# A change to a kernel

A Trainium2 kernel in raw Bass. Each change is traced through the code before it is run; then its result is given, and at the end why.

## The inputs

The reference program's inputs, by name, type and shape:

~~~text
x: float32 [3327, 256]
adj: float32 [3327, 3327]
L0_gnn_W: float32 [512, 256]
L0_gnn_a_w: float32 [256]
L0_gnn_a_b: float32 []
L0_gnn_fc_w: float32 [256, 256]
L0_gnn_fc_b: float32 [256]
L0_ffn_router_w: float32 [64, 256]
L0_ffn_w1: float32 [1024, 256]
L0_ffn_b1: float32 [1024]
L0_ffn_w2: float32 [256, 1024]
L0_ffn_b2: float32 [256]
L1_gnn_W_neigh: float32 [256, 256]
L1_gnn_b_neigh: float32 [256]
L1_gnn_W_self: float32 [256, 256]
L1_gnn_b_self: float32 [256]
L1_ffn_Wg: float32 [256, 8]
L1_ffn_bg: float32 [8]
L1_ffn_W1: float32 [8, 256, 1024]
L1_ffn_b1: float32 [8, 1024]
L1_ffn_W2: float32 [8, 512, 256]
L1_ffn_b2: float32 [8, 256]
~~~

## The kernel

This version passes the check below. Parts that the changes do not touch are left out, as marked.

~~~python
# ... lines 1 to 3 stand in the diff
ALU = mybir.AluOpType
ACT = mybir.ActivationFunctionType
AX_X = mybir.AxisListType.X
F32 = mybir.dt.float32
F16 = mybir.dt.float16
BF16 = mybir.dt.bfloat16
I32 = mybir.dt.int32
ds = bass.ds
P = 128
N = 3327
T = -(-N // P)
NP = T * P
D = 256
KD = D // P
EPS = 1e-5
ALPHA = 0.2
FAR = float(2 ** 53)
EDGE_SCALE = float(2 ** 126)
H_SCALE = float(2 ** 11)
P_SCALE = float(2 ** 15)
FULL = float(2 ** 15)
TINY = 1e-18
ROW_BOUND = float(D ** 0.5)
assert T % 2 == 0 and NP - N < P
ROW = D + 2
def wait(eng, sem, value):
    if not (isinstance(value, int) and value <= 0):
        eng.wait_ge(sem, value)
def steps(eng, body, first, last, total, unroll=2):
    assert (last - first) % unroll == 0 and unroll % 2 == 0
    for t in range(first):
        body(t, t % 2)
    with eng.Fori(first, last - unroll + 1, unroll) as i:
        for u in range(unroll):
            body(i + u, (first + u) % 2)
    for t in range(last, total):
        body(t, t % 2)
# ... lines 41 to 54 left out
def settled(eng, passed, *waits):
    for sem, count in waits:
        wait(eng, sem, count)
    eng.sem_inc(passed, 1)
class RowNorm:
    def __init__(self, nc, ctx, make, name, stats):
        sb = lambda n: ctx.enter_context(nc.sbuf_tensor(f"{name}_{n}", [P, T], F32))
# ... lines 62 to 64 left out
        self.chain, self.var_done, self.std_done = (make(f"{name}_{n}") for n in ("chain", "var_done", "std_done"))
    def deviation(self, act):
        act.wait_ge(self.var_done, 1)
        self.nc.scalar.activation(self.std[:, :], self.var[:, :], ACT.Sqrt).then_inc(self.std_done, 1)
    def finish(self, dve):
        v = self.nc.vector
        step = Chain(dve, self.chain)
        even, odd = (lambda n: self.stats[:, :, n]), (lambda n: self.stats[:, :, 3 + n])
        v.tensor_tensor(self.sum[:, :], even(1), odd(1), ALU.add).then_inc(self.chain, 1)
        v.tensor_tensor(self.gap[:, :], even(1), odd(1), ALU.subtract).then_inc(self.chain, 1)
        v.tensor_tensor(self.m2[:, :], even(2), odd(2), ALU.add).then_inc(self.chain, 1)
# ... lines 76 to 79 left out
        v.tensor_scalar(self.var_in[:, :], self.m2[:, :], 1.0 / D, EPS, ALU.mult, ALU.add).then_inc(self.chain, 1)
        step.count = 6
        dve.wait_ge(self.chain, 6)
        v.scalar_tensor_tensor(self.var[:, :], self.gap2[:, :], 0.25, self.var_in[:, :], ALU.mult,
                               ALU.add).then_inc(self.var_done, 1)
        dve.wait_ge(self.std_done, 1)
        step(v.reciprocal(self.rstd[:, :], self.std[:, :]))
    def normalise(self, h, rows, t):
        return self.nc.vector.tensor_scalar(h, rows, self.mean[:, ds(t, 1)], self.rstd[:, ds(t, 1)],
                                            ALU.subtract, ALU.mult)
class Chain:
    def __init__(self, eng, sem):
        self.eng, self.sem, self.count = eng, sem, 0
    def __call__(self, instruction):
        self.count += 1
        instruction.then_inc(self.sem, 1)
        self.eng.wait_ge(self.sem, self.count)
CK = [(c, min(c + 4, T)) for c in range(0, T, 4)]
XG = [(0, 4), (4, 10), (10, 18), (18, T)]
# ... lines 99 to 112 stand in the diff
        probs = [sb(f"probs{u}", [P, NP]) for u in range(2)]
# ... lines 114 to 184 stand in the diff
                        sp.wait_ge(mask_ready, t - 1)
                        sp.dma_start(adjf[u][:, :], adjv[t, :, :]).then_inc(adj_in[u], 16)
                    sp.dma_start(slots[t, :, :, :], blank[:, :].unsqueeze(1).to_broadcast([P, E1, ROW])
                                 ).then_inc(zeroed, 16)
            steps(sp, load, FIRST, LAST, T)
# ... lines 190 to 293 stand in the diff
        def _(dve):
            v = nc.vector
            v.memset(unit[:, :], 1.0).then_inc(unit_set, 1)
            v.memset(big[:, :], FAR).then_inc(pad_set, 1)
            v.memset(blank[:, :], 0.0).then_inc(pad_set, 1)
            for u in range(2):
                v.memset(probs[u][:, N:NP], 0.0).then_inc(pad_set, 1)
            def row_moments(n):
                a, b = XG[n]
                dve.wait_ge(x_in[n], 16)
                for i in range(a, b):
# ... lines 305 to 374 stand in the diff
            def iteration(t, u):
# ... lines 376 to 494 stand in the diff
                                                       (low, G[:, j, 0:D]))):
                        mm = nc.tensor.matmul(acc[u][:, 0:D], left, right, start=(j == 0 and n == 0),
                                              stop=(j == T - 1 and n == 2))
                if g == NG - 1:
                    mm.then_inc(acc_ready, 1)
            def iteration(t, u):
                if live(t):
                    turn(t, u, 0)
                    turn(t, u, 1)
                if live(t - 1):
# ... lines 505 to 540 stand in the diff
F0 = 1024
MF = F0 // P
CH = 2 * P
NCH = NP // CH
AHEAD = 6
E1 = 8
NADJ, NROW, COUNT_AT, TURN_ROWS_AT, ROUTE_AT = 4, 4, 8, 8, 18
F1 = 512
KF = F1 // P
NS = (2 * NP - E1) // P + E1
# ... lines 551 to 558 stand in the diff
        sem = semaphores(nc, ctx)
        X, ident, stats = t["X"], t["ident"], t["stats"]
        norm = RowNorm(nc, ctx, sem, "r0_ln", stats)
        h = sb("r0_h", [P, 2, 2, D])
        hT = [sb(f"r0_hT{u}", [P, KD, CH]) for u in range(4)]
        room = t["W1"][:, :, :, :, :].rearrange("p e k w n -> p (e k w n)")
# ... lines 565 to 575 left out
        G = sb("G", [P, MF, CH])
        Gp = [[sb(f"G_{n}{u}", [P, MF, CH], F16) for n in ("hi", "lo")] for u in range(2)]
        Y, H = t["own"], t["H"]
        spare = H[:, :, :].rearrange("p t n -> p (t n)").bitcast(F32)
        field = lambda n: spare[:, n * T * E0:(n + 1) * T * E0].rearrange("p (t e) -> p t e", t=T)
        unit = sb("unit", [P, P])
# ... lines 582 to 590 left out
        reach, rreach, g_scale = sb("reach", [P, 1]), sb("rreach", [P, 1]), sb("g_scale", [P, 1])
# ... lines 592 to 595 left out
        chosen, earlier = sb("chosen", [P, T, E0], F16), sb("earlier", [P, T, E0], F16)
# ... lines 597 to 600 left out
        ps = lambda n: ctx.enter_context(nc.psum_tensor("c_" + n, [P, 512], F32))
        psT, psH, psY = ([ps(f"{n}{u}") for u in range(2)] for n in ("psT", "psH", "psY"))
        psR = [ps(f"psR{u}") for u in range(2)]
        count_bank = [psR[1], psR[0], psT[0], psT[1]]
        r_in, w1_in, w2_in, c_in = sem("c_r"), sem("c_w1"), sem("c_w2"), sem("c_c")
        h_done, turned, hT_ready, hi_ready, lo_ready = sem("c_h"), sem("c_turned"), sem("c_hT"), sem("c_hi"), sem("c_lo")
        routed, L_taken = sem("c_routed"), sem("c_L")
        unit_set, squared, summed, rooted = sem("c_unit"), sem("c_sq"), sem("c_sum"), sem("c_root")
        scale_chain, w_hi, w_lo = sem("c_scale"), sem("c_whi"), sem("c_wlo")
        hidden, active, G_hi, G_lo = sem("c_hidden"), sem("c_active"), sem("c_Ghi"), sem("c_Glo")
        y_done, y_taken, x_ready, stats_done = sem("c_y"), sem("c_ytaken"), sem("c_x"), sem("c_stats")
# ... lines 612 to 660 left out
        def _(pool):
# ... lines 662 to 664 left out
            def residual(i):
                pool.wait_ge(y_taken, i // 2 + 1)
                nc.gpsimd.tensor_scalar(Y[:, i, :], Y[:, i, :], gate[:, i:i + 1], None, ALU.mult).then_inc(gated, 1)
                pool.wait_ge(gated, i + 1)
                nc.gpsimd.tensor_tensor(X[:, i, :], Y[:, i, :], X[:, i, :], ALU.add).then_inc(x_ready, 1)
# ... lines 670 to 678 left out
        def _(pe):
# ... lines 680 to 747 left out
            def turn_rows(r):
                pe.wait_ge(rows_done, 2 * r + 2)
                wait(pe, rowT_lo, r - 1)
                for k in range(KD):
                    for s in range(2):
                        mm = nc.tensor.transpose(psT[r % 2][:, (2 * k + s) * P:(2 * k + s + 1) * P],
                                                 h[:, r % 2, s, k * P:(k + 1) * P], ident[:, :])
                mm.then_inc(rows_turned, 1)
# ... lines 756 to 799 left out
        def _(act):
# ... lines 801 to 830 left out
            def neighbour_hi(i):
                act.wait_ge(proj_done, i + 1)
                nc.scalar.activation(H[:, i, 0:D], psR[i % 2][:, D:2 * D], ACT.Copy,
                                     scale=1.0 / (ROW_BOUND * H_SCALE)).then_inc(HN_hi, 1)
# ... lines 835 to 842 left out
            def gelu(c, b):
                act.wait_ge(hidden, 4 * c + b + 1)
                wait(act, G_lo, 4 * (c - 1) + b + 1)
                for m in (2 * b, 2 * b + 1):
                    op = nc.scalar.activation(G[:, m, :], psH[b % 2][:, (m % 2) * CH:(m % 2 + 1) * CH], ACT.Gelu,
                                              bias=b1[:, m:m + 1], scale=w1_back[:, :])
# ... lines 849 to 915 left out
            def normalise(q):
                wait(dve, turned, q - 1)
                for s in range(2):
                    norm.normalise(h[:, q % 2, s, :], X[:, 2 * q + s, :], 2 * q + s).then_inc(h_done, 1)
# ... lines 920 to 937 left out
            def row_moments(i):
                dve.wait_ge(x_ready, i + 1)
                v.bn_stats(stats[:, i, :], X[:, i, :]).then_inc(stats_done, 1)
                dve.wait_ge(stats_done, i + 1)
                v.bn_aggr(moments[:, i, :], stats[:, i, :]).then_inc(moments_ready, 1)
# ... lines 943 to 1131 left out
def aggregation_and_experts(nc, t, dram, out):
    with ExitStack() as ctx:
        sb = lambda n, s, d=F32: ctx.enter_context(nc.sbuf_tensor(n, s, d))
        sem = semaphores(nc, ctx)
        X, H, own, ident = t["X"], t["H"], t["own"], t["ident"]
# ... lines 1137 to 1144 left out
        row_stats = [sb(f"row_stats{u}", [P, 6]) for u in range(2)]
# ... lines 1146 to 1149 left out
        hT = sb("hT_r", [P, 2, KD, P])
        places, Wg, bg, descending, region = t["places"], t["Wg"], t["bg"], t["desc1"], t["region"]
        logits, score, rest, place = (sb(n, [P, 2, E1]) for n in ("logits", "score", "rest", "place"))
# ... lines 1153 to 1158 left out
        PS = ctx.enter_context(nc.psum_tensor("PS2", [P, 8, 512], F32))
        acc = [PS[:, u, :] for u in range(2)]
        psT, psC, psR = PS[:, 2, :], PS[:, 3, :], PS[:, 4, :]
        at = [0]
# ... lines 1163 to 1185 left out
        tile_f, expert_f, shift, source_f = (sb(n, [P, NS]) for n in ("tile_f", "expert_f", "shift", "source_f"))
# ... lines 1187 to 1192 left out
        adj_in = t["adj_in"]
        ones_set = sem("d_ones")
        acc_ready, deg_ready, rdeg_ready, out_ready, x_ready = (sem("d_acc"), sem("d_deg"), sem("d_rdeg"), sem("d_out"),
                                                                sem("d_x"))
        stats_done, moments_ready, std_ready, rstd_ready = (sem("d_stats"), sem("d_moments2"), sem("d_std2"),
                                                            sem("d_rstd2"))
        h_ready, h_turned, hT_ready, logits_done = sem("d_h2"), sem("d_h_turned"), sem("d_hT"), sem("d_logits")
# ... lines 1200 to 1205 left out
        x_in = [sem(f"f_x{u}") for u in range(2)]
        stored = [sem(f"f_stored{u}") for u in range(2)]
        lo_ready, taken, place_ready = sem("f_lo"), sem("f_kept"), sem("f_place")
        x_turned, hi_ready, hid_ready, hb_ready, silu_ready, act_ready = (sem("f_xt"), sem("f_xT"), sem("f_h"), sem("f_hb"),
                                                                          sem("f_silu"), sem("f_act"))
        a_turned, actT_ready, y_ready, yw_ready, ys_ready = (sem("f_at"), sem("f_aT"), sem("f_y"), sem("f_yw"), sem("f_ys"))
        weight_waits = sem("f_weight_waits")
        balanced, weighed, bw_ready, store_waits = sem("f_balanced"), sem("f_weighed"), sem("f_bw"), sem("f_store_waits")
        table_chain, total_ready, tables_ready = sem("f_chain"), sem("f_total"), sem("f_tables")
# ... lines 1215 to 1217 left out
        TOTAL = T + 4
# ... lines 1219 to 1228 left out
        def live(i):
            return 0 <= i < T
# ... lines 1231 to 1268 left out
            def deviation(i):
                act.wait_ge(moments_ready, i + 2)
                wait(act, rstd_ready, i // 2)
                nc.scalar.activation(std[:, :], moments[(i // 2) % 2][:, :, 1], ACT.Sqrt, bias=eps[:, :]).then_inc(std_ready, 1)
# ... lines 1273 to 1349 left out
        def _(pe):
# ... lines 1351 to 1363 left out
            def turn_rows(i):
                pe.wait_ge(h_ready, i + 2)
                wait(pe, hT_ready, i // 2)
                for u in range(2):
                    for k in range(KD):
                        mm = nc.tensor.transpose(psT[:, (u * KD + k) * P:(u * KD + k + 1) * P],
                                                 rows[:, row_slot(i), u, 0, k * P:(k + 1) * P], ident[:, :])
                mm.then_inc(h_turned, 1)
# ... lines 1372 to 1418 left out
            def iteration(s, u):
# ... lines 1420 to 1454 left out
        def _(dve):
# ... lines 1456 to 1459 left out
            def residual(i):
                u = i % 2
                dve.wait_ge(acc_ready, i + 1)
                v.tensor_scalar(degree[u][:, :], acc[u][:, D:D + 1], EPS, HN_scale[:, :], ALU.add,
                                ALU.mult).then_inc(deg_ready, 1)
                dve.wait_ge(deg_ready, i + 1)
                v.reciprocal(rdegree[u][:, :], degree[u][:, :]).then_inc(rdeg_ready, 1)
                dve.wait_ge(rdeg_ready, i + 1)
                v.scalar_tensor_tensor(own[:, i, :], acc[u][:, 0:D], rdegree[u][:, :], own[:, i, :], ALU.mult,
                                       ALU.add).then_inc(out_ready, 1)
                dve.wait_ge(out_ready, i + 1)
                v.scalar_tensor_tensor(X[:, i, :], own[:, i, :], 0.0, X[:, i, :], ALU.max, ALU.add).then_inc(x_ready, 1)
# ... lines 1472 to 1480 left out
            def normalise(i):
                m = moments[(i // 2) % 2]
                dve.wait_ge(std_ready, i // 2 + 1)
                v.reciprocal(rstd[:, :], std[:, :]).then_inc(rstd_ready, 1)
                dve.wait_ge(rstd_ready, i // 2 + 1)
                wait(dve, scattered[row_slot(i)], 64 * (i // 2 // NROW))
                for u in range(2):
                    v.tensor_scalar(rows[:, row_slot(i), u, 0, 0:D], X[:, i + u, :], m[:, u, 0:1], rstd[:, u:u + 1],
                                    ALU.subtract, ALU.mult).then_inc(h_ready, 1)
                v.tensor_copy(rows[:, row_slot(i), :, :, D], places[:, i:i + 2, :]).then_inc(token_ready, 1)
            def two_best(i):
                at = i * 5
# ... lines 1493 to 1572 left out
            def iteration(s, u):
# ... lines 1574 to 1621 left out
        def _(pool):
            def load(i):
                if live(i):
                    wait(pool, acc_ready, i - NADJ + 1 if i >= 2 * NADJ else 0)
                    pool.dma_start(adjh[i % NADJ][:, :], adjv[i, :, :]).then_inc(adj_in[i % NADJ], 16)
# ... lines 1627 to 1647 left out
            def store(s, u):
                settled(pool, store_waits, (bw_ready, s + 1), (yw_ready, s + 1))
                nc.gpsimd.tensor_tensor(ys[u][:, :], yw[u][:, :], bw[u][:, :], ALU.add).then_inc(ys_ready, 1)
                settled(pool, store_waits, (ys_ready, s + 1), (place_ready, s + 1))
                if not isinstance(s, int) or s > 0:
                    settled(pool, store_waits, (stored[1 - u], 8 * (s + u)))
                pool.indirect_dma_start(out=out, in_=ys[u][:, :], in_offset=None,
                                        out_offset=bass.IndirectOffsetOnAxis(ap=place_i[u][:, 0:1], axis=0),
                                        compute_op=ALU.add).then_inc(stored[u], 16)
# ... lines 1657 to 1660 left out
def gnn_program(nc, dram, out):
    with ExitStack() as ctx:
        sb = lambda n, s, d=F32: ctx.enter_context(nc.sbuf_tensor(n, s, d))
        t = {"X": sb("X", [P, T, D]), "ident": sb("ident", [P, P]), "stats": sb("stats", [P, T, 6])}
# ... lines 1665 to 1675 left out
        t["adj_in"] = [ctx.enter_context(nc.semaphore(f"adjT_in{u}")) for u in range(NADJ)]
# ... lines 1677 to 1684 left out
def kernel(**inputs):
    import numpy as np
    import concourse.bacc as bacc
    from concourse.bass_utils import run_bass_kernel_spmd
    a = {k: np.asarray(v) for k, v in inputs.items()}
    full = lambda v, shape: np.ascontiguousarray(np.broadcast_to(v, shape))
    flip = lambda v: np.ascontiguousarray(v.T)
    adj = np.pad(a["adj"], ((0, NP - N), (0, NP - N)))
# ... lines 1693 to 1698 stand in the diff
        "ab": full(a["L0_gnn_a_b"].reshape(1, 1), (P, 1)),
        "ident": np.eye(P, dtype=np.float32),
        "fcw": np.ascontiguousarray(a["L0_gnn_fc_w"]),
        "fcb": full(a["L0_gnn_fc_b"], (P, D)),
        "rwT": flip(a["L0_ffn_router_w"]),
        "order0": full(np.arange(E0, 0, -1, dtype=np.float32) / (2 * E0), (P, E0)),
        "tri": np.triu(np.ones((P, P), np.float16), 1),
        "ones": np.ones((P, P), np.float16),
# ... lines 1707 to 1732 left out
    dram = {k: nc.dram_tensor(k + "_dram", v.shape, mybir.dt.from_np(v.dtype), kind="ExternalInput").ap()
            for k, v in arrays.items()}
# ... lines 1735 to 1739 left out
~~~

## The check

Each version is built for the chip and then run in the instruction-level simulator with its race detector on. The run must end, and the outputs must be finite and agree with the reference within bounds. A version can fail by a data race, a semaphore race, a deadlock, NaN or inf, wrong values, a read of memory that it has not written, or a refusal by the build. The simulator fills memory that was never written with NaN and refuses most reads of bytes that still belong to an earlier tile.

## Change 1, to the kernel above

~~~diff
--- before.py
+++ after.py
@@ -1,3 +1,4 @@
+import math
 from contextlib import ExitStack
 import concourse.bass as bass
 from concourse import mybir
@@ -99,14 +100,17 @@
 TG = [(0, 8), (8, 16), (16, 24), (24, T)]
 NG = len(TG)
 NPAIR = T // 2
+LOG_P_SCALE = 15 * math.log(2.0)
+def wide(ap, shape):
+    return ap.unsqueeze(2).to_broadcast(shape)
 def attention(nc, t, dram):
     with ExitStack() as ctx:
         sb = lambda n, s, d=F32: ctx.enter_context(nc.sbuf_tensor(n, s, d))
         sem = semaphores(nc, ctx)
         X, ident, stats = t["X"], t["ident"], t["stats"]
         G = sb("G", [P, T, 2 * D], F16)
-        S1 = sb("S1", [P, T])
         S2row = sb("S2row", [P, NP])
+        S2low = sb("S2low", [P, NP])
         adjf = [sb(f"adjf{u}", [P, NP]) for u in range(2)]
         bias = [sb(f"maskbias{u}", [P, NP], BF16) for u in range(2)]
         score = [sb(f"score{u}", [P, NP]) for u in range(2)]
@@ -114,71 +118,66 @@
         PT = sb("PT", [P, 4, NP], F16)
         PThi = [PT[:, 2 * u, :] for u in range(2)]
         PTlo = [PT[:, 2 * u + 1, :] for u in range(2)]
-        hT_flat = PT[:, :, :].rearrange("p q n -> p (q n)").bitcast(F32)
-        fcwx = sb("fcwx", [P, KD, D + 2])
-        fcw = sb("fcw", [P, KD, D])
-        WT = sb("WT", [P, KD, 2 * D])
+        xT = PT[:, :, :].rearrange("p q n -> p (q n)").bitcast(F32).rearrange("p (t k n) -> p t k n", t=T, k=KD)
+        WT = score[1][:, 0:KD * 2 * D].rearrange("p (k n) -> p k n", k=KD)
+        fcw = score[1][:, KD * 2 * D:KD * 3 * D].rearrange("p (k n) -> p k n", k=KD)
+        raw = sb("raw", [P, 8 * P])
+        fcwx = raw[:, 0:KD * (D + 2)].rearrange("p (k n) -> p k n", k=KD)
+        unit = raw[:, 8 * P - P:8 * P]
         aw = sb("aw", [P, KD])
-        ab = sb("ab", [P, 1])
-        U2b = sb("U2b", [P, KD, P])
-        unit = sb("unit", [P, P])
+        ab, ab_low = sb("ab", [P, 1]), sb("ab_low", [P, 1])
         fsq, fnorm, ffloor, frecip, g_scale, g_back = (sb(n, [P, 1]) for n in ("fsq", "fnorm", "ffloor", "frecip",
                                                                                "g_scale", "g_back"))
-        hbuf = sb("hbuf", [P, 8, D])
-        big = sb("big", [P, 1])
+        row_gain = sb("row_gain", [P, T])
+        S12 = sb("S12", [P, T, 2])
+        S1low = sb("S1low", [P, T])
+        big, spent = sb("big", [P, 1]), sb("spent", [P, 1])
         small = lambda n: [sb(f"{n}{u}", [P, 1]) for u in range(2)]
-        rowmax, shifted, leaky, straight, sloped, total = (small(n) for n in ("rowmax", "shifted", "leaky", "straight",
-                                                                              "sloped", "total"))
-        rtotal = sb("rtotal", [P, T])
-        rscale = sb("rscale", [P, T])
+        rowmax, shift_by, total, rtotal, rscale = (small(n) for n in ("rowmax", "shift_by", "total", "rtotal", "rscale"))
+        attended = [sb(f"attended{u}", [P, D]) for u in range(2)]
         blank = sb("blank", [P, ROW])
         lsum, lmean, lgap, lgap2, lm2, lvar_in, lvar, lstd, lrstd = (sb(f"ln0_{n}", [P, T]) for n in (
             "sum", "mean", "gap", "gap2", "m2", "var_in", "var", "std", "rstd"))
         PS = ctx.enter_context(nc.psum_tensor("PS", [P, 8, 512], F32))
-        psT = [PS[:, 2 * g:2 * g + 2, :].rearrange("p b n -> p (b n)") for g in range(2)]
-        acc = [PS[:, 4 + u, :] for u in range(2)]
-        psG = [PS[:, 2 + 2 * q:4 + 2 * q, :] for q in range(2)]
+        psT = [PS[:, 2 * g:2 * g + 2, :].rearrange("p b n -> p (b n)") for g in range(3)]
+        acc = [PS[:, 6 + u, :] for u in range(2)]
+        psG = [PS[:, b:b + 2, :] for b in (2, 4, 0)]
         psR = [PS[:, 6 + q, :] for q in range(2)]
+        psU, psM = PS[:, 0, :], PS[:, 1, :]
         x_in = [sem(f"x_in{n}") for n in range(len(XG))]
-        ident_in, u_in, fcw_in = sem("a_ident"), sem("a_uin"), sem("a_fcw")
-        x_stats, var_done, std_done = sem("a_xstats"), sem("a_var"), sem("a_std")
-        h_done, h_turned, hT_ready = sem("a_h"), sem("a_turned"), sem("a_hT")
-        u_done, u_copied, row_done, row_copied = sem("a_u"), sem("a_ucp"), sem("a_row"), sem("a_rowcp")
+        xT_in = [sem(f"xT_in{n}") for n in range(len(XG))]
+        ident_in, u_in, fcw_in, ab_in = sem("a_ident"), sem("a_uin"), sem("a_fcw"), sem("a_ab")
+        x_stats, var_done, std_done, gained = sem("a_xstats"), sem("a_var"), sem("a_std"), sem("a_gain")
+        u_done, u_copied, mean_done, centred = sem("a_u"), sem("a_ucp"), sem("a_mean"), sem("a_centred")
+        row_done, row_copied = sem("a_row"), sem("a_rowcp")
         ln_chain = [sem(f"a_chain{n}") for n in range(len(XG))]
-        g_done, g_hi, g_lo, fcb_added = sem("a_g"), sem("a_ghi"), sem("a_glo"), sem("a_fcb")
-        unit_set, f_squared, f_summed, f_rooted, f_chain = (sem("a_unit"), sem("a_fsq"), sem("a_fsum"), sem("a_froot"),
-                                                            sem("a_fchain"))
+        g_done, g_hi, g_lo, s_ready, fcb_added = sem("a_g"), sem("a_ghi"), sem("a_glo"), sem("a_s"), sem("a_fcb")
+        s_low, unit_set, f_squared, f_summed, f_rooted, f_chain = (sem("a_slow"), sem("a_unit"), sem("a_fsq"),
+                                                                   sem("a_fsum"), sem("a_froot"), sem("a_fchain"))
         zeroed, spare_in, pad_set, mask_waits = sem("b_zeroed"), sem("b_spare"), sem("b_pad"), sem("b_mask_waits")
         adj_in = [sem(f"adj_in{u}") for u in range(2)]
-        mask_ready, masked_ready, small_ready, shift_ready = sem("b_mask"), sem("b_masked"), sem("b_small"), sem("b_shift")
-        straight_ready, sloped_ready = sem("b_straight"), sem("b_sloped")
+        mask_ready, leaky_ready, masked_ready, shift_ready = sem("b_mask"), sem("b_leaky"), sem("b_masked"), sem("b_shift")
         probs_ready, turned, hi_ready, lo_ready = sem("b_probs"), sem("b_turned"), sem("b_hi"), sem("b_lo")
-        acc_ready, scale_ready, x_ready, stats_done = sem("b_acc"), sem("b_scale"), sem("b_x"), sem("b_stats")
+        pool_hi, pool_lo, exp_waits, add_waits = sem("b_pool_hi"), sem("b_pool_lo"), sem("b_exp_waits"), sem("b_add_waits")
+        inverted, acc_ready, scale_ready, weighed = sem("b_inverted"), sem("b_acc"), sem("b_scale"), sem("b_weighed")
+        x_ready, stats_done = sem("b_x"), sem("b_stats")
         block = ctx.enter_context(nc.Block())
         adjv = dram["adj"].rearrange("(t p) j -> t p j", p=P)
         slots = dram["slot_rows"].rearrange("(t s p) d -> t p s d", p=P, s=E1)
-        FIRST, LAST, TOTAL = 4, T - 4, T + 2
+        FIRST, LAST, TOTAL = 4, T - 4, T + 3
         def live(t):
             return not isinstance(t, int) or 0 <= t < T
-        def hT(c, k):
-            a, b = CK[c]
-            at = a * KD * P + k * (b - a) * P
-            return hT_flat[:, at:at + (b - a) * P]
-        def hT_tile(i, k):
-            c = i // 4
-            return hT(c, k)[:, (i - CK[c][0]) * P:(i - CK[c][0] + 1) * P]
         @block.sync
         def _(sp):
             for n, (a, b) in enumerate(XG):
+                sp.dma_start(xT[:, a:b, :, :], dram["xT"][:, a:b, :, :]).then_inc(xT_in[n], 16)
                 sp.dma_start(X[:, a:b, :], dram["x"][:, a:b, :]).then_inc(x_in[n], 16)
-            for n in range(len(XG)):
-                sp.wait_ge(x_in[n], 16)
-            sp.wait_ge(fcw_in, 16)
             for u in range(2):
                 sp.dma_start(adjf[u][:, :], adjv[u, :, :]).then_inc(adj_in[u], 16)
             sp.wait_ge(pad_set, 4)
             sp.dma_start(blank[:, D:D + 1], dram["spare"]).then_inc(spare_in, 16)
             sp.wait_ge(spare_in, 16)
+            sp.wait_ge(adj_in[1], 16)
             def load(t, u):
                 if live(t):
                     if not isinstance(t, int) or t > 1:
@@ -190,104 +189,117 @@
             sp.wait_ge(zeroed, 16 * T)
         @block.gpsimd
         def _(pool):
+            pool.wait_ge(adj_in[1], 16)
             for a, b in XG:
-                pool.wait_ge(h_done, b)
+                pool.wait_ge(x_stats, b)
                 fcb = dram["fcb"].unsqueeze(1).to_broadcast([P, b - a, D])
                 pool.dma_start(X[:, a:b, :], fcb, accum_op=ALU.add).then_inc(fcb_added, 16)
-            pool.wait_ge(fcb_added, 16 * len(XG))
+            def shift(t, u):
+                settled(pool, add_waits, (masked_ready, t + 1))
+                nc.gpsimd.tensor_scalar(shift_by[u][:, :], rowmax[u][:, :], -1.0, LOG_P_SCALE,
+                                        ALU.mult, ALU.add).then_inc(shift_ready, 1)
+            def split(t, u, g):
+                a, b = TG[g]
+                settled(pool, add_waits, (hi_ready, NG * t + g + 1))
+                nc.gpsimd.tensor_copy(PThi[u][:, a * P:b * P], raw[:, :]).then_inc(pool_hi, 1)
+                settled(pool, add_waits, (pool_hi, t + 1))
+                nc.gpsimd.tensor_tensor(PTlo[u][:, a * P:b * P], raw[:, :], PThi[u][:, a * P:b * P],
+                                        ALU.subtract).then_inc(pool_lo, 1)
+            def residual(t, u):
+                if isinstance(t, int) and t == 0:
+                    pool.wait_ge(fcb_added, 16 * len(XG))
+                settled(pool, add_waits, (weighed, t + 1))
+                nc.gpsimd.tensor_tensor(X[:, t, :], X[:, t, :], attended[u][:, :], ALU.add).then_inc(x_ready, 1)
+            def iteration(t, u):
+                if live(t + 2):
+                    shift(t + 2, u)
+                if live(t):
+                    split(t, u, 2)
+                if live(t - 2):
+                    residual(t - 2, u)
+            shift(0, 0)
+            shift(1, 1)
+            steps(pool, iteration, FIRST, LAST, TOTAL)
         @block.scalar
         def _(act):
-            act.dma_start(ident[:, :], dram["ident"]).then_inc(ident_in, 16)
             act.dma_start(WT[:, :, :], dram["WT"].rearrange("(k p) n -> p k n", p=P)).then_inc(u_in, 16)
             act.dma_start(aw[:, :], dram["aw"]).then_inc(u_in, 16)
-            act.dma_start(ab[:, :], dram["ab"]).then_inc(u_in, 16)
             act.dma_start(fcw[:, :, :], dram["fcw"].rearrange("(k p) n -> p k n", p=P)).then_inc(fcw_in, 16)
+            act.dma_start(ident[:, :], dram["ident"]).then_inc(ident_in, 16)
+            act.dma_start(ab[:, :], dram["ab"]).then_inc(ab_in, 16)
             def deviation(n):
                 a, b = XG[n]
                 act.wait_ge(var_done, n + 1)
                 nc.scalar.activation(lstd[:, a:b], lvar[:, a:b], ACT.Sqrt).then_inc(std_done, 1)
-            def hT_back(c):
-                a, b = CK[c]
-                act.wait_ge(h_turned, c + 1)
-                nc.scalar.copy(hT_flat[:, a * KD * P:b * KD * P], psT[0][:, 0:(b - a) * KD * P]).then_inc(hT_ready, 1)
             def row_back(c):
                 a, b = CK[c]
                 act.wait_ge(row_done, c + 1)
-                nc.scalar.copy(S2row[:, a * P:b * P], psR[c % 2][:, 0:(b - a) * P]).then_inc(row_copied, 1)
-            def G_hi(q):
-                act.wait_ge(g_done, q + 1)
-                if q == 0:
-                    act.wait_ge(f_chain, 4)
-                nc.scalar.activation(G[:, 2 * q:2 * q + 2, 0:D], psG[q % 2][:, :, 0:D], ACT.Copy,
-                                     scale=g_scale[:, :]).then_inc(g_hi, 1)
+                nc.scalar.activation(S2row[:, a * P:b * P], psR[c % 2][:, 0:(b - a) * P], ACT.Identity,
+                                     bias=ab[:, :]).then_inc(row_copied, 1)
+                nc.scalar.activation(S2low[:, a * P:b * P], psR[c % 2][:, 0:(b - a) * P], ACT.Identity,
+                                     bias=ab_low[:, :], scale=ALPHA).then_inc(row_copied, 1)
+            def G_hi(i):
+                act.wait_ge(s_ready, i // 2 + 1)
+                nc.scalar.activation(G[:, i, 0:D], psG[(i // 2) % 3][:, i % 2, 0:D], ACT.Copy,
+                                     scale=row_gain[:, i:i + 1]).then_inc(g_hi, 1)
             def hi(t, u, g):
                 a, b = TG[g]
                 act.wait_ge(turned, NG * t + g + 1)
                 if g == 0:
                     wait(act, acc_ready, t - 1)
-                nc.scalar.activation(PThi[u][:, a * P:b * P], psT[g % 2][:, 0:(b - a) * P], ACT.Copy,
-                                     scale=P_SCALE).then_inc(hi_ready, 1)
+                if g == 2:
+                    settled(act, exp_waits, (pool_lo, t))
+                    nc.scalar.copy(raw[:, :], psT[g % 3][:, 0:(b - a) * P]).then_inc(hi_ready, 1)
+                    return
+                nc.scalar.copy(PThi[u][:, a * P:b * P], psT[g % 3][:, 0:(b - a) * P]).then_inc(hi_ready, 1)
             def no_edge(t, u):
                 act.wait_ge(adj_in[u], 8 * (t - u) + 16)
                 wait(act, masked_ready, t - 1)
                 nc.scalar.activation(bias[u][:, 0:N], adjf[u][:, 0:N], ACT.Relu, bias=big[:, :],
                                      scale=-EDGE_SCALE).then_inc(mask_ready, 1)
-            def straight_exp(t, u):
-                act.wait_ge(shift_ready, 2 * t + 2)
-                wait(act, turned, NG * (t - 1))
-                nc.scalar.activation(probs[u][:, 0:N], score[u][:, 0:N], ACT.Exp,
-                                     bias=straight[u][:, :]).then_inc(straight_ready, 1)
-            def sloped_exp(t, u):
-                act.wait_ge(straight_ready, t + 1)
-                nc.scalar.activation(score[u][:, 0:N], score[u][:, 0:N], ACT.Exp, bias=sloped[u][:, :],
-                                     scale=ALPHA).then_inc(sloped_ready, 1)
+            def exponent(t, u):
+                settled(act, exp_waits, (shift_ready, t + 1), (turned, NG * (t - 1)), (inverted, t - 1))
+                nc.scalar.activation(probs[u][:, 0:N], score[u][:, 0:N], ACT.Exp, bias=shift_by[u][:, :],
+                                     accum_out=total[u][:, :]).then_inc(probs_ready, 1)
+            def weigh(t, u):
+                settled(act, exp_waits, (acc_ready, t + 1), (scale_ready, t + 1), (x_ready, t - 1))
+                nc.scalar.activation(attended[u][:, :], acc[u][:, 0:D], ACT.Copy,
+                                     scale=rscale[u][:, :]).then_inc(weighed, 1)
             def iteration(t, u):
-                if live(t + 1):
-                    straight_exp(t + 1, 1 - u)
                 if live(t):
                     hi(t, u, 0)
+                if live(t + 1):
+                    exponent(t + 1, 1 - u)
+                if live(t - 2):
+                    weigh(t - 2, u)
+                if live(t):
                     hi(t, u, 1)
-                if live(t + 1):
-                    sloped_exp(t + 1, 1 - u)
-                if live(t):
                     hi(t, u, 2)
                     hi(t, u, 3)
                 if live(t + 3):
                     no_edge(t + 3, 1 - u)
             deviation(0)
-            deviation(1)
-            hT_back(0)
-            deviation(2)
-            hT_back(1)
-            row_back(0)
-            deviation(3)
-            hT_back(2)
-            row_back(1)
             act.wait_ge(fcw_in, 16)
             nc.scalar.activation(probs[0][:, 0:KD * D], fcw[:, :, :].rearrange("p k d -> p (k d)"), ACT.Square,
                                  accum_out=fsq[:, :]).then_inc(f_squared, 1)
-            hT_back(3)
-            row_back(2)
             act.wait_ge(f_summed, 1)
-            nc.scalar.activation(fnorm[:, :], psG[0][:, 0, 0:1], ACT.Sqrt).then_inc(f_rooted, 1)
+            nc.scalar.activation(fnorm[:, :], psR[0][:, 0:1], ACT.Sqrt).then_inc(f_rooted, 1)
+            act.wait_ge(ab_in, 16)
             act.wait_ge(pad_set, 4)
+            for n, (a, b) in enumerate(XG):
+                if n > 0:
+                    deviation(n)
+                if n == len(XG) - 1:
+                    nc.scalar.activation(spent[:, :], big[:, :], ACT.Exp, scale=-1.0).then_inc(exp_waits, 1)
+                for i in range(a, b):
+                    G_hi(i)
+                    if i % 4 == 3 and i >= 7:
+                        row_back((i - 7) // 4)
+            for c in range((T - 8) // 4 + 1, len(CK)):
+                row_back(c)
             no_edge(0, 0)
-            hT_back(4)
-            row_back(3)
-            hT_back(5)
-            row_back(4)
-            hT_back(6)
-            row_back(5)
-            row_back(6)
-            G_hi(0)
-            G_hi(1)
             no_edge(1, 1)
-            straight_exp(0, 0)
-            G_hi(2)
-            G_hi(3)
-            sloped_exp(0, 0)
-            for q in range(4, NPAIR):
-                G_hi(q)
+            exponent(0, 0)
             no_edge(2, 0)
             steps(act, iteration, FIRST, LAST, TOTAL)
         @block.vector
@@ -305,70 +317,49 @@
                     v.bn_stats(stats[:, i, :], X[:, i, :]).then_inc(x_stats, 1)
                 even, odd = (lambda m: stats[:, a:b, m]), (lambda m: stats[:, a:b, 3 + m])
                 dve.wait_ge(x_stats, b)
-                v.tensor_tensor(lsum[:, a:b], even(1), odd(1), ALU.add).then_inc(ln_chain[n], 1)
                 v.tensor_tensor(lgap[:, a:b], even(1), odd(1), ALU.subtract).then_inc(ln_chain[n], 1)
                 v.tensor_tensor(lm2[:, a:b], even(2), odd(2), ALU.add).then_inc(ln_chain[n], 1)
-                dve.wait_ge(ln_chain[n], 3)
-                v.tensor_scalar(lmean[:, a:b], lsum[:, a:b], 0.5, None, ALU.mult).then_inc(ln_chain[n], 1)
+                dve.wait_ge(ln_chain[n], 2)
                 v.tensor_tensor(lgap2[:, a:b], lgap[:, a:b], lgap[:, a:b], ALU.mult).then_inc(ln_chain[n], 1)
                 v.tensor_scalar(lvar_in[:, a:b], lm2[:, a:b], 1.0 / D, EPS, ALU.mult, ALU.add).then_inc(ln_chain[n], 1)
-                dve.wait_ge(ln_chain[n], 6)
+                dve.wait_ge(ln_chain[n], 4)
                 v.scalar_tensor_tensor(lvar[:, a:b], lgap2[:, a:b], 0.25, lvar_in[:, a:b], ALU.mult,
                                        ALU.add).then_inc(var_done, 1)
-            def inverse(n):
+            def gains(n):
                 a, b = XG[n]
                 dve.wait_ge(std_done, n + 1)
                 v.reciprocal(lrstd[:, a:b], lstd[:, a:b]).then_inc(ln_chain[n], 1)
-                dve.wait_ge(ln_chain[n], 7)
-            def normalise(n):
-                for i in range(*XG[n]):
-                    wait(dve, h_turned, (i - 8) // 4 + 1 if i >= 8 else 0)
-                    v.tensor_scalar(hbuf[:, i % 8, :], X[:, i, :], lmean[:, i:i + 1], lrstd[:, i:i + 1],
-                                    ALU.subtract, ALU.mult).then_inc(h_done, 1)
-            def G_lo(q):
-                dve.wait_ge(g_hi, q + 1)
-                v.scalar_tensor_tensor(G[:, 2 * q:2 * q + 2, D:2 * D], psG[q % 2][:, :, 0:D], g_scale[:, :],
-                                       G[:, 2 * q:2 * q + 2, 0:D], ALU.mult, ALU.subtract).then_inc(g_lo, 1)
-                v.tensor_scalar(S1[:, 2 * q:2 * q + 2], psG[q % 2][:, :, D], ab[:, :], None, ALU.add).then_inc(g_lo, 1)
+                dve.wait_ge(ln_chain[n], 5)
+                v.tensor_scalar(row_gain[:, a:b], lrstd[:, a:b], g_scale[:, :], None, ALU.mult).then_inc(gained, 1)
+                dve.wait_ge(gained, n + 1)
+            def row_scores(q):
+                dve.wait_ge(g_done, q + 1)
+                v.tensor_tensor(S12[:, 2 * q:2 * q + 2, :], psG[q % 3][:, :, D:D + 2],
+                                wide(lrstd[:, 2 * q:2 * q + 2], [P, 2, 2]), ALU.mult).then_inc(s_ready, 1)
+            def G_lo(i):
+                dve.wait_ge(g_hi, i + 1)
+                v.scalar_tensor_tensor(G[:, i, D:2 * D], psG[(i // 2) % 3][:, i % 2, 0:D], row_gain[:, i:i + 1],
+                                       G[:, i, 0:D], ALU.mult, ALU.subtract).then_inc(g_lo, 1)
+            def leaky(t, u):
+                settled(dve, mask_waits, (probs_ready, t - 1))
+                v.scalar_tensor_tensor(score[u][:, 0:N], S2low[:, 0:N], S1low[:, ds(t, 1)], S2row[:, 0:N], ALU.add,
+                                       ALU.max).then_inc(leaky_ready, 1)
             def masked(t, u):
-                settled(dve, mask_waits, (mask_ready, t + 1), (probs_ready, t - 1))
-                v.tensor_tensor_reduce(score[u][:, 0:N], S2row[:, 0:N], bias[u][:, 0:N], 1.0, -2 * FAR,
+                settled(dve, mask_waits, (mask_ready, t + 1), (leaky_ready, t + 1), (shift_ready, t - 1))
+                v.tensor_tensor_reduce(score[u][:, 0:N], score[u][:, 0:N], bias[u][:, 0:N], 1.0, -2 * FAR,
                                        ALU.subtract, ALU.max, rowmax[u][:, :]).then_inc(masked_ready, 1)
-            def shift(t, u):
-                dve.wait_ge(masked_ready, t + 1)
-                v.tensor_tensor(shifted[u][:, :], rowmax[u][:, :], S1[:, ds(t, 1)],
-                                ALU.add).then_inc(small_ready, 1)
-            def leak(t, u):
-                dve.wait_ge(small_ready, 2 * t + 1)
-                v.scalar_tensor_tensor(leaky[u][:, :], shifted[u][:, :], ALPHA, shifted[u][:, :],
-                                       ALU.mult, ALU.max).then_inc(small_ready, 1)
-            def exp_biases(t, u):
-                dve.wait_ge(small_ready, 2 * t + 2)
-                v.tensor_tensor(straight[u][:, :], S1[:, ds(t, 1)], leaky[u][:, :],
-                                ALU.subtract).then_inc(shift_ready, 1)
-                v.scalar_tensor_tensor(sloped[u][:, :], S1[:, ds(t, 1)], ALPHA, leaky[u][:, :], ALU.mult,
-                                       ALU.subtract).then_inc(shift_ready, 1)
-            def combine(t, u):
-                dve.wait_ge(sloped_ready, t + 1)
-                v.scalar_tensor_tensor(probs[u][:, 0:N], score[u][:, 0:N], 1.0, probs[u][:, 0:N], ALU.mult,
-                                       ALU.max, accum_out=total[u][:, :]).then_inc(probs_ready, 1)
             def lo(t, u, g):
                 a, b = TG[g]
                 dve.wait_ge(hi_ready, NG * t + g + 1)
-                v.scalar_tensor_tensor(PTlo[u][:, a * P:b * P], psT[g % 2][:, 0:(b - a) * P], P_SCALE,
-                                       PThi[u][:, a * P:b * P], ALU.mult, ALU.subtract).then_inc(lo_ready, 1)
+                v.tensor_tensor(PTlo[u][:, a * P:b * P], psT[g % 3][:, 0:(b - a) * P], PThi[u][:, a * P:b * P],
+                                ALU.subtract).then_inc(lo_ready, 1)
             def invert_total(t, u):
                 dve.wait_ge(probs_ready, t + 1)
-                v.reciprocal(rtotal[:, ds(t, 1)], total[u][:, :]).then_inc(scale_ready, 1)
+                v.reciprocal(rtotal[u][:, :], total[u][:, :]).then_inc(inverted, 1)
             def row_scale(t, u):
-                dve.wait_ge(scale_ready, 2 * t + 1)
-                v.tensor_scalar(rscale[:, ds(t, 1)], rtotal[:, ds(t, 1)], g_back[:, :], None,
-                                ALU.mult).then_inc(scale_ready, 1)
-            def residual(t, u):
-                dve.wait_ge(scale_ready, 2 * t + 2)
-                dve.wait_ge(acc_ready, t + 1)
-                v.scalar_tensor_tensor(X[:, t, :], acc[u][:, 0:D], rscale[:, ds(t, 1)], X[:, t, :], ALU.mult,
-                                       ALU.add).then_inc(x_ready, 1)
+                dve.wait_ge(inverted, t + 1)
+                wait(dve, weighed, t - 1)
+                v.tensor_scalar(rscale[u][:, :], rtotal[u][:, :], g_back[:, :], None, ALU.mult).then_inc(scale_ready, 1)
             def row_stats(t):
                 dve.wait_ge(x_ready, t + 1)
                 v.bn_stats(stats[:, t, :], X[:, t, :]).then_inc(stats_done, 1)
@@ -376,119 +367,98 @@
                 if live(t + 2):
                     masked(t + 2, u)
                 if live(t):
+                    lo(t, u, 0)
+                    invert_total(t, u)
+                    lo(t, u, 1)
                     row_scale(t, u)
-                if live(t - 2):
-                    residual(t - 2, u)
+                if live(t - 3):
+                    row_stats(t - 3)
                 if live(t):
-                    lo(t, u, 0)
-                if live(t - 2):
-                    row_stats(t - 2)
-                if live(t + 2):
-                    shift(t + 2, u)
-                if live(t):
-                    lo(t, u, 1)
-                if live(t + 2):
-                    leak(t + 2, u)
-                if live(t + 2):
-                    exp_biases(t + 2, u)
-                if live(t + 1):
-                    combine(t + 1, 1 - u)
-                if live(t):
-                    lo(t, u, 2)
                     lo(t, u, 3)
-                if live(t + 1):
-                    invert_total(t + 1, 1 - u)
+                if live(t + 3):
+                    leaky(t + 3, 1 - u)
             row_moments(0)
-            row_moments(1)
-            inverse(0)
-            normalise(0)
-            row_moments(2)
-            inverse(1)
-            normalise(1)
-            dve.wait_ge(u_done, 1)
             dve.wait_ge(fcw_in, 16)
             for k in range(KD):
-                v.tensor_copy(U2b[:, k, :], psR[1][:, 2 + k:3 + k].to_broadcast([P, P])).then_inc(u_copied, 1)
                 v.tensor_copy(fcwx[:, k, 0:D], fcw[:, k, :]).then_inc(u_copied, 1)
-                v.tensor_copy(fcwx[:, k, D:D + 2], psR[1][:, k:k + 3:2]).then_inc(u_copied, 1)
-            row_moments(3)
-            inverse(2)
-            normalise(2)
-            inverse(3)
-            normalise(3)
+            dve.wait_ge(u_done, 1)
+            for k in range(KD):
+                v.tensor_copy(fcwx[:, k, D:D + 2], psU[:, k:k + 3:2]).then_inc(u_copied, 1)
             dve.wait_ge(f_rooted, 1)
             v.tensor_scalar(ffloor[:, :], fnorm[:, :], TINY, None, ALU.max).then_inc(f_chain, 1)
             dve.wait_ge(f_chain, 1)
             v.reciprocal(frecip[:, :], ffloor[:, :]).then_inc(f_chain, 1)
-            v.tensor_scalar(g_back[:, :], ffloor[:, :], ROW_BOUND / (FULL * P_SCALE), None, ALU.mult).then_inc(f_chain, 1)
+            v.tensor_scalar(g_back[:, :], ffloor[:, :], ROW_BOUND / FULL, None, ALU.mult).then_inc(f_chain, 1)
             dve.wait_ge(f_chain, 3)
             v.tensor_scalar(g_scale[:, :], frecip[:, :], FULL / ROW_BOUND, None, ALU.mult).then_inc(f_chain, 1)
+            dve.wait_ge(mean_done, 1)
+            for k in range(KD):
+                v.scalar_tensor_tensor(fcwx[:, k, :], psM[:, 0:D + 2], -1.0 / D, fcwx[:, k, :], ALU.mult,
+                                       ALU.add).then_inc(centred, 1)
+            dve.wait_ge(ab_in, 16)
+            v.tensor_scalar(ab_low[:, :], ab[:, :], ALPHA, None, ALU.mult).then_inc(pad_set, 1)
             dve.wait_ge(f_chain, 4)
-            dve.wait_ge(u_in, 48)
-            G_lo(0)
-            G_lo(1)
-            dve.wait_ge(row_copied, len(CK))
-            dve.wait_ge(g_lo, 2)
-            def first_scores(t, u):
-                masked(t, u)
-                shift(t, u)
-                leak(t, u)
-                exp_biases(t, u)
-            first_scores(0, 0)
-            G_lo(2)
-            G_lo(3)
-            first_scores(1, 1)
-            G_lo(4)
-            G_lo(5)
-            G_lo(6)
-            combine(0, 0)
-            invert_total(0, 0)
-            for q in range(7, NPAIR):
-                G_lo(q)
-            dve.wait_ge(g_lo, 2 * NPAIR)
-            dve.wait_ge(fcb_added, 16 * len(XG))
+            for n, (a, b) in enumerate(XG):
+                if n > 0:
+                    row_moments(n)
+                gains(n)
+                row_scores(a // 2)
+                for q in range(a // 2, b // 2):
+                    if 2 * q + 2 < b:
+                        row_scores(q + 1)
+                    G_lo(2 * q)
+                    G_lo(2 * q + 1)
+            dve.wait_ge(s_ready, NPAIR)
+            v.tensor_scalar(S1low[:, :], S12[:, :, 0], ALPHA - 1.0, None, ALU.mult).then_inc(s_low, 1)
+            dve.wait_ge(s_low, 1)
+            dve.wait_ge(row_copied, 2 * len(CK))
+            leaky(0, 0)
+            masked(0, 0)
+            leaky(1, 1)
+            masked(1, 1)
+            leaky(2, 0)
             steps(dve, iteration, FIRST, LAST, TOTAL)
         @block.tensor
         def _(pe):
-            def turn_rows(c):
-                a, b = CK[c]
-                wait(pe, hT_ready, c)
-                for i in range(a, b):
-                    pe.wait_ge(h_done, i + 1)
+            def project(q):
+                wait(pe, g_lo, 2 * (q - 2))
+                for i in (2 * q, 2 * q + 1):
+                    for n, (a, b) in enumerate(XG):
+                        if i == a:
+                            pe.wait_ge(xT_in[n], 16)
                     for k in range(KD):
-                        at = (k * (b - a) + i - a) * P
-                        mm = nc.tensor.transpose(psT[0][:, at:at + P], hbuf[:, i % 8, k * P:(k + 1) * P], ident[:, :])
-                mm.then_inc(h_turned, 1)
-            def score_row(c):
-                a, b = CK[c]
-                pe.wait_ge(hT_ready, c + 1)
-                wait(pe, row_copied, c - 1)
-                for k in range(KD):
-                    mm = nc.tensor.matmul(psR[c % 2][:, 0:(b - a) * P], U2b[:, k, :], hT(c, k), start=(k == 0),
-                                          stop=(k == KD - 1))
-                mm.then_inc(row_done, 1)
-            def project(q):
-                wait(pe, g_lo, 2 * (q - 1))
-                for j in range(2):
-                    for k in range(KD):
-                        mm = nc.tensor.matmul(psG[q % 2][:, j, 0:D + 2], hT_tile(2 * q + j, k), fcwx[:, k, :],
+                        mm = nc.tensor.matmul(psG[q % 3][:, i % 2, 0:D + 2], xT[:, i, k, :], fcwx[:, k, :],
                                               start=(k == 0), stop=(k == KD - 1))
                 mm.then_inc(g_done, 1)
+            def spread(q):
+                c = q // 2
+                pe.wait_ge(s_ready, q + 1)
+                wait(pe, row_copied, 2 * (c - 1))
+                for i in (2 * q, 2 * q + 1):
+                    at = (i - CK[c][0]) * P
+                    mm = nc.tensor.transpose(psR[c % 2][:, at:at + P], S12[:, i, 1:2].to_broadcast([P, P]), ident[:, :])
+                if 2 * q + 2 == CK[c][1]:
+                    mm.then_inc(row_done, 1)
             def turn(t, u, g):
                 a, b = TG[g]
                 if g == 0:
                     pe.wait_ge(probs_ready, t + 1)
-                wait(pe, hi_ready, NG * t + g - 1)
-                wait(pe, lo_ready, NG * t + g - 1)
+                if g == 2:
+                    wait(pe, hi_ready, NG * (t - 1) + 3)
+                else:
+                    wait(pe, lo_ready, 3 * t + (g == 3))
                 for j in range(a, b):
-                    mm = nc.tensor.transpose(psT[g % 2][:, (j - a) * P:(j - a + 1) * P],
+                    mm = nc.tensor.transpose(psT[g % 3][:, (j - a) * P:(j - a + 1) * P],
                                              probs[u][:, j * P:(j + 1) * P], ident[:, :])
                 mm.then_inc(turned, 1)
             def products(t, u, g):
                 a, b = TG[g]
-                pe.wait_ge(lo_ready, NG * t + g + 1)
+                if g == 2:
+                    pe.wait_ge(pool_lo, t + 1)
+                else:
+                    pe.wait_ge(lo_ready, 3 * t + (1, 2, 0, 3)[g])
                 if g == 0:
-                    wait(pe, x_ready, t - 1)
+                    wait(pe, weighed, t - 1)
                 for j in range(a, b):
                     high, low = PThi[u][:, j * P:(j + 1) * P], PTlo[u][:, j * P:(j + 1) * P]
                     for n, (left, right) in enumerate(((high, G[:, j, 0:D]), (high, G[:, j, D:2 * D]),
@@ -505,36 +475,35 @@
                     products(t - 1, 1 - u, 0)
                 if live(t):
                     turn(t, u, 2)
+                if live(t - 1):
+                    products(t - 1, 1 - u, 1)
+                if live(t):
                     turn(t, u, 3)
                 if live(t - 1):
-                    products(t - 1, 1 - u, 1)
                     products(t - 1, 1 - u, 2)
                     products(t - 1, 1 - u, 3)
-            pe.wait_ge(u_in, 48)
+            pe.wait_ge(u_in, 32)
             for m in range(2 * KD):
                 for k in range(KD):
-                    mm = nc.tensor.matmul(psR[1][:, m:m + 1], WT[:, k, m * P:(m + 1) * P], aw[:, k:k + 1],
+                    mm = nc.tensor.matmul(psU[:, m:m + 1], WT[:, k, m * P:(m + 1) * P], aw[:, k:k + 1],
                                           start=(k == 0), stop=(k == KD - 1))
             mm.then_inc(u_done, 1)
-            pe.wait_ge(ident_in, 16)
-            turn_rows(0)
-            turn_rows(1)
-            pe.wait_ge(u_copied, 3 * KD)
-            score_row(0)
-            turn_rows(2)
-            score_row(1)
             pe.wait_ge(unit_set, 1)
             pe.wait_ge(f_squared, 1)
-            nc.tensor.matmul(psG[0][:, 0, 0:1], unit[:, :], fsq[:, :], start=True, stop=True).then_inc(f_summed, 1)
-            for c in range(3, len(CK)):
-                turn_rows(c)
-                score_row(c - 1)
-            score_row(len(CK) - 1)
-            pe.wait_ge(f_rooted, 1)
-            for q in range(NPAIR):
-                project(q)
-            pe.wait_ge(g_lo, 2 * NPAIR)
-            pe.wait_ge(pad_set, 4)
+            nc.tensor.matmul(psR[0][:, 0:1], unit[:, :], fsq[:, :], start=True, stop=True).then_inc(f_summed, 1)
+            pe.wait_ge(u_copied, 2 * KD)
+            for k in range(KD):
+                mm = nc.tensor.matmul(psM[:, 0:D + 2], unit[:, :], fcwx[:, k, :], start=(k == 0), stop=(k == KD - 1))
+            mm.then_inc(mean_done, 1)
+            pe.wait_ge(ident_in, 16)
+            pe.wait_ge(centred, KD)
+            for q in range(NPAIR + 2):
+                if q < NPAIR:
+                    project(q)
+                if q >= 2:
+                    spread(q - 2)
+            pe.wait_ge(row_copied, 2 * len(CK))
+            pe.wait_ge(g_lo, T)
             steps(pe, iteration, FIRST, LAST, TOTAL)
 E0 = 64
 CAP = 256
@@ -551,8 +520,6 @@
 SLOT_TILES = E1 * T
 assert NS * P >= 2 * NP
 assert NCH * CH == NP and AHEAD < NCH
-def wide(ap, shape):
-    return ap.unsqueeze(2).to_broadcast(shape)
 def capacity_ffn(nc, t, dram):
     with ExitStack() as ctx:
         sb = lambda n, s, d=F32: ctx.enter_context(nc.sbuf_tensor("c_" + n, s, d))
@@ -1693,6 +1660,7 @@
     adj_tiles = np.ascontiguousarray(adj.reshape(T, P, T, P).transpose(0, 3, 2, 1)).reshape(T, P, NP)
     arrays = {
         "x": np.ascontiguousarray(np.pad(a["x"], ((0, NP - N), (0, 0))).reshape(T, P, D).transpose(1, 0, 2)),
+        "xT": np.ascontiguousarray(np.pad(a["x"], ((0, NP - N), (0, 0))).reshape(T, P, KD, P).transpose(3, 0, 2, 1)),
         "adj": adj,
         "WT": flip(a["L0_gnn_W"]),
         "aw": flip(a["L0_gnn_a_w"].reshape(KD, P)),
~~~

### Trace

1. Hunks in order.
- `math` is imported, `wide` moves up, `LOG_P_SCALE` is new.
- Buffers: S1, hbuf, U2b and others go. S2low, raw, row_gain, S12, S1low, spent and attended come. xT overlays PT. WT and fcw overlay score[1]. fcwx and unit overlay raw.
- PSUM: psT becomes three pairs (banks 0-1, 2-3, 4-5), acc takes 6 and 7, psG takes 2-3, 4-5, 0-1, psR takes 6 and 7, psU bank 0, psM bank 1.
- SP loads xT. Pool gains shift, split and residual. ACT loses the two-exp scheme and gains weigh. DVE gains leaky and centring. PE projects from xT and spreads S12. The host adds "xT". TOTAL is T+3 = 29.

2. Shapes. T=26, NP=3328, NPAIR=13, seven chunks in CK. PT holds 4·3328·2 = 26624 bytes = 6656 fp32 = 26·2·128, so xT fits exactly. In raw, fcwx takes 0:516 and unit 896:1024, so they do not overlap. WT takes 0:1024 and fcw 1024:1536 of score[1]. The host array `.reshape(T, P, KD, P).transpose(3, 0, 2, 1)` gives [feature, tile, k, token], which is the lhsT that `xT[:, i, k, :]` needs.

3. Space. Six arrays of 26624 (X, G, adjf, score, probs, PT) make 159744. S2row, S2low and the two maskbias arrays 39936, raw 4096, attended 2048, blank 1032, ident 512 and stats 624 bring 207992; the small tensors add about 1440, giving 209432 against about 208 KiB. What lines 1665 to 1675 allocate before attention is left out. The change itself removes about 18.2 KB and adds about 19.9 KB, so it grows by under 2 KB; no printed line shows an overflow.

4. Algebra. `-1.0 / D` times psM (ones times fcwx, summed over k) centres the columns, so rstd·(x·centred W) equals the normalised product. leaky computes max(α(S2+ab)+(α−1)S1, S2+ab), which is leaky(z)−S1; the softmax drops S1. The exp bias −rowmax+15 ln 2 caps probs at 2^15, inside fp16, and total carries the same factor, which matches `ROW_BOUND / FULL`. An all-masked row has score −2^53 and bias 2^53 (10.4 is rounded away), so probs are 1 and total 3327: uniform and finite.

5. Does a setup overlay get overwritten early? score[1] is first rewritten by `leaky(1, 1)`, after DVE passed u_done (WT read) and f_rooted, which follows the Square that read fcw. raw is first rewritten by hi(0,0,2), which waits turned 3; PE issues that turn after `pe.wait_ge(g_lo, T)`, when all projections have been read. The same wait protects xT under PThi. All three close.

6. Setup PSUM. project(2) writes banks 0-1, where psU and psM lay; `pe.wait_ge(centred, KD)` follows both readers. project(q) waits g_lo 2(q−2): q=3 needs 2, pair 0 fully read by G_lo, itself behind G_hi and row_scores. G_hi(1) reads bank 3 while G_lo(0) reads bank 2: distinct. spread(0) writes bank 6, where fnorm was read; s_ready 1 comes after DVE's wait on f_rooted. spread for chunk c waits row_copied 2(c−1): chunk 2 needs 2, both reads of chunk 0.

7. Can setup lock? ACT's row_back(0) stands after G_hi(7) and needs spread(1), which follows project(3) (g_lo 2). row_back(1), after G_hi(11), needs project(5) (g_lo 6) and s_ready 4. row_back(4), after G_hi(23), needs project(11) (g_lo 18) and s_ready 10, the first row_scores of the last group. row_back(6) needs spread(12) at q=14, gated by row_copied 10. deviation(n) stands before group n's G_hi and after the previous group's, while DVE's gains(n) follows the previous G_lo; no cycle.

8. ab_low increments pad_set to 5, yet ACT waits 4 before `bias=ab_low[:, :]`. Is that a race? ACT's row_back also waits row_done, which follows s_ready from row_scores, a DVE instruction later than ab_low. The Trainium skill states that the VectorE queue is strict FIFO, and in-order, and engine-attached increments fire on completion. So s_ready from a later instruction, with several DVE waits between, follows ab_low. The waits for 4 are met only by the four memsets of the same queue that increment `pad_set`. This holds, though it is less direct than the others.

9. Removed waits. PE's wait on pad_set went, but probs pads reach PE through probs_ready, and ACT passed pad_set 4. f_chain 4 left G_hi; row_gain is settled by DVE's `gained` wait before s_ready. The fcb add waits x_stats b, so the statistics have read X, and residual(0) waits all 64 of fcb_added.

10. Main loop PSUM. lo runs three times per tile. turn(t,0) and turn(t,1) wait 3t, covering lo(t−1,3) on pair 0. turn(t,3) waits 3t+1, lo(t,0). turn(t,2) waits hi_ready 4(t−1)+3, the copy out of pair 2. For t=4: 12, 13 and 15. products waits 3t+1, 3t+2, pool_lo t+1 and 3t+3. acc is guarded by weighed t−1.

11. Main loop SBUF. raw: ACT waits pool_lo t. total: inverted t−1. score: leaky waits probs_ready t−1, masked waits leaky_ready t+1. rowmax: shift_ready t−1. shift_by is rewritten after masked(t), behind exponent(t−2). attended: x_ready t−1. rscale: weighed t−1. PTlo follows hi(t,0), which waits acc_ready t−1.

12. Liveness at middle trip t=10. ACT exponent(11) needs shift 11 (Pool trip 9) and inverted 10 (DVE trip 9). weigh(8) needs acc_ready 9, from PE trip 9. DVE leaky(13) needs exponent(11), same trip; masked(12) needs no_edge(12), ACT trip 9. PE products(9,2) needs split(9), Pool trip 9. row_stats(7) needs residual(7), Pool trip 9. All point backwards. Last trip 28: row_stats(25); Pool's residual(25) is at 27. In the Fori, t reaches 21, so t+3 = 24 is in range.

13. Operands. Pool touches raw, PThi, X, attended and [P,1] tiles, all SBUF. DVE instructions take one PSUM tensor each. The step-0 broadcast of S12 into the transpose is an access pattern along the free dimension; no rule cited forbids it. `spent` is written only.

14. Weighing. No fault survived. The riskiest access is ACT's read of ab_low behind `pad_set` 4; `pe.wait_ge(s_ready, q + 1)` with row_done closes it through DVE order. Remaining doubt lies in unseen allocations. The forecast is that it should pass.

Verdict before the run: it passes the check (chance of passing: 82 in 100).

### Result

The version passed the check. It also gave the right result on a Trainium2 chip.

## Why change 1 passed

A near version failed with a data race:

~~~text
PsumBankConflict: PSUM bank conflict (core 0): DVE READ(PS) and the earlier PE WRITE(PS) both use PSUM bank 0, partitions 0-31, and nothing orders them: the earlier instruction is PE instruction #9 and engine DVE is only synchronized with PE instructions through #8.
Prior Instruction I-1144 :  PE Matmult wait:S[a_fsq]>=1 out=[dt.float32@PS_set+4:[[4096, 128], [1, 1]]] in=[dt.float32@fsq_set:[[1, 128], [1, 1]], dt.float32@raw_set+896:[[1024, 128], [1, 128]]] start_tensor_calc=True stop_tensor_calc=True tile_size=(128, 128) tile_position=(0, 0)  update:S[a_fsum]++1
[cut]
~~~

From that version to this one:

~~~diff
--- before.py
+++ after.py
@@ -240,5 +240,5 @@
                                      bias=ab_low[:, :], scale=ALPHA).then_inc(row_copied, 1)
             def G_hi(i):
-                act.wait_ge(g_done, i // 2 + 1)
+                act.wait_ge(s_ready, i // 2 + 1)
                 nc.scalar.activation(G[:, i, 0:D], psG[(i // 2) % 3][:, i % 2, 0:D], ACT.Copy,
                                      scale=row_gain[:, i:i + 1]).then_inc(g_hi, 1)
@@ -284,5 +284,5 @@
                                  accum_out=fsq[:, :]).then_inc(f_squared, 1)
             act.wait_ge(f_summed, 1)
-            nc.scalar.activation(fnorm[:, :], psU[:, 2 * KD:2 * KD + 1], ACT.Sqrt).then_inc(f_rooted, 1)
+            nc.scalar.activation(fnorm[:, :], psR[0][:, 0:1], ACT.Sqrt).then_inc(f_rooted, 1)
             act.wait_ge(ab_in, 16)
             act.wait_ge(pad_set, 4)
@@ -292,5 +292,4 @@
                 if n == len(XG) - 1:
                     nc.scalar.activation(spent[:, :], big[:, :], ACT.Exp, scale=-1.0).then_inc(exp_waits, 1)
-                act.wait_ge(gained, n + 1)
                 for i in range(a, b):
                     G_hi(i)
@@ -404,6 +403,8 @@
                     row_moments(n)
                 gains(n)
+                row_scores(a // 2)
                 for q in range(a // 2, b // 2):
-                    row_scores(q)
+                    if 2 * q + 2 < b:
+                        row_scores(q + 1)
                     G_lo(2 * q)
                     G_lo(2 * q + 1)
@@ -490,5 +491,5 @@
             pe.wait_ge(unit_set, 1)
             pe.wait_ge(f_squared, 1)
-            nc.tensor.matmul(psU[:, 2 * KD:2 * KD + 1], unit[:, :], fsq[:, :], start=True, stop=True).then_inc(f_summed, 1)
+            nc.tensor.matmul(psR[0][:, 0:1], unit[:, :], fsq[:, :], start=True, stop=True).then_inc(f_summed, 1)
             pe.wait_ge(u_copied, 2 * KD)
             for k in range(KD):
~~~

The likeliest break was PSUM bank 0 during setup. `psU` is bank 0 and holds u in columns 0 to 3, written by PE's first 2·KD·KD = 8 matmuls. DVE reads them after `u_done` with `v.tensor_copy(fcwx[:, k, D:D + 2], psU[:, k:k + 3:2])`. PE's ninth matmul, the `fsq` sum, waits only for `unit_set` and `f_squared`, so nothing orders it with those reads.

The near version wrote that sum to `psU[:, 2 * KD:2 * KD + 1]`. The message names the write: PE instruction #9, waiting on `a_fsq`, bank 0, with DVE synchronized only through #8. The DVE read is the `tensor_copy` above: no other DVE instruction reads bank 0 between `u_done`, which is #8's increment, and `dve.wait_ge(f_rooted, 1)`, which follows #9. Column 4 and columns 0 to 3 are disjoint, yet the PSUM page states that different engines collide on one bank and quadrant whatever the address. That rule decides the case; the message agrees.

Here the sum goes to `psR[0][:, 0:1]`, bank 6. ACT reads it after `f_summed`. `spread(0)` rewrites bank 6 only after `s_ready`, which DVE raises past `dve.wait_ge(f_rooted, 1)`. PE's next write to bank 0 follows `pe.wait_ge(centred, KD)`, after DVE's copies.

Hunks 2 and 5 move the read and the write together.

The trace in hindsight. The forecast was right. Step 6 decided it: it put the sum in bank 6, closed bank 6's reuse with `f_rooted` and bank 0's with `centred`. It did not test the ninth matmul against DVE's `psU` copies, the pair that failed in the near version.

Step 12, "All point backwards", is false: `leaky(13)` needs `exponent(11)` of the same trip, as the step itself says; no cycle follows, because the waits of `exponent(11)` ask only for trip-9 work, and `hi(10, 0)` ahead of it on ACT needs the same trip's `turn(10, 0)`, which itself needs only trip-9 work.

Step 3 left the total open over left-out allocations; the build's success settles that they fit. Step 13 closed the broadcast transpose on "no rule cited forbids it"; the build, simulator and chip runs accepted it. Its list of Pool operands omits `PTlo`, which `split` writes; that is SBUF too. The doubt in step 8 over `ab_low` behind `pad_set` 4 is settled for the checker by the pass.

To carry over. When a setup matmul's scratch result is moved to another PSUM bank, check every other engine's read of that bank for an ordering with the new write, even where the columns are disjoint.
